# A change to a kernel

A Trainium2 kernel in raw Bass. Each change is traced through the code before it is run; then its result is given, and at the end why.

## The inputs

The reference program's inputs, by name, type and shape:

~~~text
x: float32 [4, 256, 64, 64]
L0_conv_Wq: float32 [32, 256]
L0_conv_Wk: float32 [32, 256]
L0_conv_Wv: float32 [256, 256]
L0_conv_Wo: float32 [256, 256]
L0_conv_gamma: float32 [1]
L1_conv_mag_w: float32 [256, 256]
L1_conv_mag_b: float32 [256]
L1_conv_phase_w: float32 [512, 512]
L1_conv_phase_b: float32 [512]
L1_conv_mag_gamma: float32 [256]
L1_conv_mag_beta: float32 [256]
L1_conv_mag_mean: float32 [256]
L1_conv_mag_var: float32 [256]
L1_conv_phase_gamma: float32 [512]
L1_conv_phase_beta: float32 [512]
L1_conv_phase_mean: float32 [512]
L1_conv_phase_var: float32 [512]
L1_conv_alpha: float32 [1]
~~~

## The kernel

This version passes the check below. Parts that the changes do not touch are left out, as marked.

~~~python
import concourse.bass as bass
from concourse import mybir
from contextlib import ExitStack
B, C, HW = 4, 256, 64 * 64
DQK = 32
CT = C // 128
CH = 512
NCH = HW // CH
MT = HW // 128
SUB = CH // 128
ALL = B * NCH
ROWS, WID = CH // 64, 64
LOWN = CH // 4
SCALE = DQK ** -0.5
EPS = 1e-5
SHIFT = 9.0
EVEN_FIRST = NCH // 2 + 1
UW = C + 1
LEAD = 2
ROUND_X, ROUND_CONV, SCAN, NEGATIVE = 9, 14, 12, 26
DOUBLE = (8, 10, 13, 15, 17, 24, 27)
MAXIMA = [(j, m) for j in range(SUB) for m in range(NCH)]
class Plan:
    def __init__(self, steps, before=None):
        self.numbered, self.number = {}, {}
        for t, tasks in sorted(steps.items()):
            self.numbered[t] = [(len(self.number) + i, task) for i, task in enumerate(tasks)]
            self.number.update({task: n for n, task in self.numbered[t]})
        self.uses = len(self.number) // 2
        assert len(self.number) % 2 == 0
        kind, turns = before or (None, 0)
        self.first = kind.first + turns if kind else 0
        self.start = kind.start + kind.uses * turns if kind else 0
def steps_with_maxima(steps):
    left = list(MAXIMA)
    for t in range(4, 29):
        for _ in range(2 if t in DOUBLE else 1):
            steps.setdefault(t, []).append(("max",) + left.pop(0))
    assert not left
    steps[29] = [("negmax",)]
    return steps
FULL = Plan(steps_with_maxima({0: [("kq",), ("u", 0)], 2: [("u", 1)], 5: [("y", 0)], 6: [("y", 1)], 19: [("low", 0)],
                               20: [("low", 1)], 21: [("high", 0)], 23: [("high", 1)]}))
LAST = Plan(steps_with_maxima({4: [("y", 0)], 5: [("y", 1)], 19: [("low", 0, 1)], 21: [("high", 0)], 23: [("high", 1)]}),
            before=(FULL, ALL - NCH))
FINAL = Plan({4: [("y", 0)], 5: [("y", 1)], 19: [("low", 0)], 20: [("low", 1)], 21: [("high", 0)], 23: [("high", 1)]},
             before=(LAST, NCH - 1))
TAIL = Plan({0: [("y", 0), ("y", 1), ("low", 0), ("low", 1), ("high", 0), ("high", 1)]}, before=(FINAL, 1))
MAXIMA_BY_KEYS = [(j, m) for m in range(NCH) for j in range(SUB)]
FIRST = [("wu", 0), ("wu", 1)] + [("max",) + jm for jm in MAXIMA_BY_KEYS] + [("negmax",)]
def attention_conv(nc, x, wqk, wv, wo, phase_w, mag_w, params, gamma, alpha, out, q_dram):
    f32, f32r, f16 = mybir.dt.float32, mybir.dt.float32r, mybir.dt.float16
    ALU, ACT, AX = mybir.AluOpType, mybir.ActivationFunctionType, mybir.AxisListType
# ... lines 54 to 57 left out
    with ctx:
        def sb(name, shape, dt=f32):
            return ctx.enter_context(nc.sbuf_tensor(name, shape, dt))
        def sem(name):
            return ctx.enter_context(nc.semaphore(name))
# ... lines 63 to 66 left out
        wkq = [sb(f"wkq{i}", [128, CT, 4 * DQK], f32r) for i in range(2)]
        wu = [sb(f"wu{i}", [128, CT, C], f32r) for i in range(2)]
        wp = [sb(f"wp{i}", [128, 2 * CT, C], f32r) for i in range(2)]
        wm = [sb(f"wm{i}", [128, CT, C], f32r) for i in range(2)]
        ident = sb("ident", [128, 128])
        par = sb("par", [128, 5, 2, CT])
        var = sb("var", [128, 2, CT])
        half = sb("half", [128, 2, CT])
        spare = sb("spare", [128, 4])
        quarter = sb("quarter", [128, 1])
        rstd = sb("rstd", [128, 2, CT])
        bnA = sb("bnA", [128, 2, CT])
        bnB = sb("bnB", [128, 2, CT])
        al1 = sb("al1", [128, 1])
# ... lines 81 to 89 left out
        xb, xr, xs = sb("xb", [128, CT, CH]), sb("xr", [128, CT, CH]), sb("xs", [128, CT, CH])
        xbh, xbl = sb("xbh", [128, CT, CH], f32r), sb("xbl", [128, CT, CH], f32r)
# ... lines 92 to 112 left out
        wraw_p = high[:, :, :, :].rearrange("p t r w -> p (t r w)").rearrange("p (t n) -> p t n", n=C)
        wraw_m = p32[:, 0, :].rearrange("p (t n) -> p t n", n=C)
        wraw_v = p32[:, 1, :].rearrange("p (t n) -> p t n", n=C)
        wraw_o = on[:, 0:CT, :]
        wraw_qk = on[:, CT:2 * CT, 0:2 * DQK]
        x0 = [buf.bitcast(f32)[:, 0:HW].rearrange("p (i t n) -> p i t n", t=CT, n=CH)
              for buf in (ul[1][:, :, :].rearrange("p m n -> p (m n)"), uh_flat[1][:, :])]
        odd_hi, odd_lo = [buf[:, :, 1:ROWS + 1, :].rearrange("p t r w -> p t (r w)") for buf in (hh, hl)]
        O = [ctx.enter_context(nc.psum_tensor(f"O{i}", [128, 512], f32)) for i in range(SUB)]
        S = [ctx.enter_context(nc.psum_tensor(f"S{i}", [128, 512], f32)) for i in range(2)]
        M = [ctx.enter_context(nc.psum_tensor(f"M{i}", [128, 512], f32)) for i in range(2)]
        PK = [[O[0], O[1], O[2]], [O[3], S[0], S[1]]]
        w_loaded, par_loaded = sem("w_loaded"), sem("par_loaded")
        x0_loaded = [sem(f"x0_loaded{c}") for c in range(NCH)]
        scan_loaded, scanned = [sem("scan_even_loaded"), sem("scan_odd_loaded")], sem("scanned")
        xb_loaded, xr_loaded, xs_loaded = sem("xb_loaded"), sem("xr_loaded"), sem("xs_loaded")
        x_hi, x_split = [sem("even_hi"), sem("odd_hi")], [sem("even_split"), sem("odd_split")]
        qsave_ready, qsave_free, qraw_loaded, qst_ready = sem("qsave_ready"), sem("qsave_free"), sem("qraw_loaded"), sem("qst_ready")
        consts, pool_step = sem("consts"), sem("pool_step")
        w_hi, w_split, wu_hi = sem("w_hi"), sem("w_split"), sem("wu_hi")
        bound, reduced, sstep, scaled, dstep = sem("bound"), sem("reduced"), sem("sstep"), sem("scaled"), sem("dstep")
        var_ready, bn_ready = sem("var_ready"), sem("bn_ready")
        proj_filled, proj_hi, proj_free = sem("proj_filled"), sem("proj_hi"), sem("proj_free")
# ... lines 136 to 147 left out
        low4_ready, rstd_ready, banks_set, pmax_reduced = sem("low4_ready"), sem("rstd_ready"), sem("banks_set"), sem("pmax_reduced")
        FB = (len(FIRST) + 1) // 2, len(FIRST) // 2
        def use(plan, g, n):
            return plan.uses * g + (FB[n % 2] + plan.start - plan.uses * plan.first + n // 2)
        def emptied(eng, plan, g, *tasks):
            for task in tasks:
                n = plan.number[task]
                eng.wait_ge(m_free[n % 2], use(plan, g, n) + 1)
        def kind_of(plan, kind):
            return [task for task in plan.number if task[0] == kind]
# ... lines 158 to 171 left out
        HR = ROWS // 2
        def rows(buf, t, r):
            return buf[:, t, :, :].rearrange("p (h two) (w s) -> p two h w s", two=2, s=2)[:, r]
        def spread(buf, t):
            return buf[:, t, :].rearrange("p (h w a) -> p h w a", h=HR, a=1).to_broadcast([128, HR, WID // 2, 2])
# ... lines 177 to 195 left out
        def low_conv_in(eng, ops, g):
            eng.wait_ge(hh_ready, g + 1)
            for t in range(CT):
                for r in (0, HR):
                    ops.tensor_tensor(hl[:, t, 1 + r:1 + r + HR, :], high[:, t, r:r + HR, :],
                                            hh[:, t, 1 + r:1 + r + HR, :].bitcast(f32), ALU.subtract)
            ops.tensor_tensor(hl[:, :, 0, :], high[:, :, ROWS - 1, :], hh[:, :, 0, :].bitcast(f32), ALU.subtract)
            ops.tensor_tensor(ll[:, :, :], low[:, :, :], lh[:, :, :].bitcast(f32), ALU.subtract).then_inc(conv_in, 1)
        block = ctx.enter_context(nc.Block())
        @block.sync
        def _(sp):
            sp.dma_start(wraw_v, wv.rearrange("(t p) n -> p t n", p=128)).then_inc(w_loaded, 16)
            sp.dma_start(wraw_o, wo.rearrange("(t p) n -> p t n", p=128)).then_inc(w_loaded, 16)
            sp.dma_start(wraw_qk, wqk.rearrange("(t p) n -> p t n", p=128)).then_inc(w_loaded, 16)
            for c in range(2):
                sp.dma_start(x0[c % 2][:, c // 2], x_v[0, c]).then_inc(x0_loaded[c], 16)
            sp.dma_start(wraw_p, phase_w.rearrange("(t p) n -> p t n", p=128)).then_inc(w_loaded, 16)
            sp.dma_start(wraw_m, mag_w.rearrange("(t p) n -> p t n", p=128)).then_inc(w_loaded, 16)
            sp.dma_start(par[:, :, :, :], params).then_inc(par_loaded, 16)
            sp.dma_start(gam[:, :], gamma.partition_broadcast(128)).then_inc(par_loaded, 16)
            sp.dma_start(al1[:, :], alpha.partition_broadcast(128)).then_inc(par_loaded, 16)
            for c in range(2, NCH):
                sp.dma_start(x0[c % 2][:, c // 2], x_v[0, c]).then_inc(x0_loaded[c], 16)
            sp.dma_start(xb[:, :, :], x_v[1, 0]).then_inc(xb_loaded, 16)
            def fetch_q(slot):
                for s in range(3):
                    src = q_dram[slot] if isinstance(slot, int) else q_dram[slot].rearrange("k q n -> (k q) n")
                    sp.dma_start(qraw[s * DQK:(s + 1) * DQK, :], src).then_inc(qraw_loaded, 16)
            for c in range(2):
                sp.dma_start((xr, xs)[c % 2][:, :, :], x_v[1, c]).then_inc(scan_loaded[c % 2], 16)
            for c in range(NCH):
                sp.wait_ge(qsave_ready, c + 1)
# ... lines 228 to 273 left out
        def _(pe):
            def wide(bank, stat, mov, last=None):
                products = [(a, b) for pa, pb in ((0, 0), (0, 1), (1, 0)) for a, b in zip(stat[pa], mov[pb])]
                for i, (a, b) in enumerate(products):
                    ins = nc.tensor.matmul(bank, a, b, start=(i == 0), stop=(i == len(products) - 1))
                return ins
            def project_kq(bank, xs):
                return wide(bank[:, :], [[wkq[v][:, t, :] for t in range(CT)] for v in range(2)],
                            [[xs[v][:, t, :] for t in range(CT)] for v in range(2)])
            def project_u(bank, xs, half_i):
                for m in range(2):
                    px = slice((2 * half_i + m) * 128, (2 * half_i + m + 1) * 128)
                    ins = wide(bank[:, m * C:(m + 1) * C], [[xs[v][:, t, px] for t in range(CT)] for v in range(2)],
                               [[wu[v][:, t, :] for t in range(CT)] for v in range(2)])
                return ins
            def transposed(bank, h):
                for j in range(SUB):
                    ins = nc.tensor.transpose(bank[:, j * 128:(j + 1) * 128], on[:, j, h * 128:(h + 1) * 128], ident[:, :])
                return ins
            def low_conv(bank, *tiles):
                for i, o in enumerate(tiles):
                    ins = wide(bank[:, i * LOWN:(i + 1) * LOWN],
                               [[wm[v][:, t, o * 128:(o + 1) * 128] for t in range(CT)] for v in range(2)],
                               [[(lh, ll)[v][:, t, :] for t in range(CT)] for v in range(2)])
                return ins
            def high_conv(bank, oh):
                return wide(bank[:, :], [[wp[v][:, s * CT + t, oh * 128:(oh + 1) * 128] for s in range(2) for t in range(CT)]
                                         for v in range(2)],
                            [[(hh, hl)[v][:, t, 1 - s:1 - s + ROWS, :].rearrange("p r w -> p (r w)")
                              for s in range(2) for t in range(CT)] for v in range(2)])
            def max_scores(bank, j, keys_at):
                return nc.tensor.matmul(bank[:, :], qst[:, j * 128:(j + 1) * 128], kst[0:96, keys_at],
                                        start=True, stop=True)
            def negmax_rows(bank):
                for j in range(SUB):
                    ins = nc.tensor.transpose(bank[:, j * 128:(j + 1) * 128],
                                              nmax[:, j:j + 1].to_broadcast([128, 128]), ident[:, :])
                return ins
            pe.wait_ge(w_loaded, 5 * 16)
            pe.wait_ge(consts, 1)
            for n in range(2):
                for t in range(CT):
                    ins = nc.tensor.matmul(M[n][:, 0:C], wraw_v[:, t, n * 128:(n + 1) * 128],
                                           wraw_o[:, t, :], start=(t == 0), stop=(t == CT - 1))
                ins.then_inc(m_filled[n], 1)
            nc.tensor.transpose(O[0][:, 0:128], ident[:, :], ident[:, :]).then_inc(pv_done, 1)
            pe.wait_ge(w_split, 1)
            for n in range(CT):
                pe.wait_ge(m_free[n], 1)
            def first_max(m, j):
                n = 2 + j
                pe.wait_ge(m_free[n % 2], SUB // 2 * m + n // 2)
                max_scores(M[n % 2], j, ds(m * CH, CH)).then_inc(m_filled[n % 2], 1)
            def first_projections(i, s, xs, with_maxima):
                m = 2 * i + s - 2
                pe.wait_ge(x_split[s], i + 1)
                pe.wait_ge(proj_free, 6 * i + 3 * s + 1)
                project_kq(PK[s][0], xs).then_inc(proj_filled, 1)
                if with_maxima:
                    first_max(m, 0)
                    first_max(m, 1)
                for hf in range(2):
                    project_u(PK[s][1 + hf], xs, hf).then_inc(proj_filled, 1)
                    if with_maxima:
                        first_max(m, 2 + hf)
            FIRST_X = ((0, (xbh, xbl)), (1, (odd_hi, odd_lo)))
            for s, xs in FIRST_X:
                first_projections(0, s, xs, False)
            pe.wait_ge(qst_ready, 1)
            with pe.Fori(1, NCH // 2) as i:
                for s, xs in FIRST_X:
                    first_projections(i, s, xs, True)
            pe.wait_ge(proj_free, 4 + 3 * NCH)
            for m in (NCH - 2, NCH - 1):
                for j in range(SUB):
                    first_max(m, j)
            n = len(FIRST) - 1
            pe.wait_ge(m_free[n % 2], n // 2)
            pe.wait_ge(nmax_ready, 1)
            negmax_rows(M[n % 2]).then_inc(m_filled[n % 2], 1)
            pe.wait_ge(m_free[0], FB[0])
            def scores(g, parity, t):
                if t >= LEAD:
                    pe.wait_ge(probs_ready, MT * g + t - 1)
                at = parity * HW + t * 128
                nc.tensor.matmul(S[t % 2][:, :], kst[:, at:at + 128], qcur[:, :],
                                 start=True, stop=True).then_inc(s_filled, 1)
            def tasks(g, plan, keys_next, t):
                for n, task in plan.numbered.get(t, []):
                    kind = task[0]
                    bank = M[n % 2]
                    pe.wait_ge(m_free[n % 2], use(plan, g, n))
                    if kind in ("kq", "u"):
                        pe.wait_ge(x_split[0], EVEN_FIRST + g)
                        ins = project_kq(bank, (xbh, xbl)) if kind == "kq" else project_u(bank, (xbh, xbl), task[1])
                    elif kind == "y":
                        pe.wait_ge(on_ready, g + 2)
                        ins = transposed(bank, task[1])
                    elif kind == "low":
# ... lines 373 to 414 left out
            for n, task in TAIL.numbered[0]:
                pe.wait_ge(m_free[n % 2], use(TAIL, ALL, n))
                if task[0] == "y":
                    pe.wait_ge(on_ready, ALL + 2)
                    ins = transposed(M[n % 2], task[1])
                elif task[0] == "low":
                    pe.wait_ge(conv_in, ALL + 1)
                    ins = low_conv(M[n % 2], *task[1:])
                else:
                    ins = high_conv(M[n % 2], task[1])
                ins.then_inc(m_filled[n % 2], 1)
        @block.scalar
        def _(act):
            act.wait_ge(w_loaded, 5 * 16)
            for s in range(4):
                src = slice(DQK, 2 * DQK) if s < 3 else slice(0, DQK)
                nc.scalar.activation(wkq[0][:, :, s * DQK:(s + 1) * DQK], wraw_qk[:, :, src], ACT.Copy)
            nc.scalar.activation(wp[0][:, :, :], wraw_p, ACT.Copy)
            nc.scalar.activation(wm[0][:, :, :], wraw_m, ACT.Copy).then_inc(w_hi, 1)
            for n in range(CT):
                act.wait_ge(m_filled[n], 1)
                nc.scalar.activation(wu[0][:, n, :], M[n][:, 0:C], ACT.Copy).then_inc(wu_hi, 1)
            for s, hi in ((0, xbh[:, :, :]), (1, odd_hi)):
                act.wait_ge(x0_loaded[s], 16)
                nc.scalar.activation(hi, x0[s][:, 0], ACT.Copy).then_inc(x_hi[s], 1)
            act.wait_ge(scaled, 1)
            for c in range(2, NCH):
                act.wait_ge(x0_loaded[c], 16)
            def take_projections(i, s):
                filled = 6 * i + 3 * s
                act.wait_ge(proj_filled, filled + 1)
                nc.scalar.activation(kst[0:96, ds((2 * i + s) * CH, CH)], PK[s][0][0:96, :], ACT.Copy).then_inc(proj_hi, 1)
                act.wait_ge(qsave_free, 16 * (2 * i + s + 1))
                nc.scalar.activation(qsave[96:128, :], PK[s][0][96:128, :], ACT.Copy).then_inc(qsave_ready, 1)
                for hf in range(2):
                    act.wait_ge(proj_filled, filled + 2 + hf)
                    nc.scalar.activation(uh[0][:, ds((2 * i + s) * SUB + 2 * hf, 2), 0:C],
                                         PK[s][1 + hf][:, :].rearrange("p (m n) -> p m n", n=C),
                                         ACT.Copy, scale=uscale[0][:, 0:1]).then_inc(proj_hi, 1)
            FIRST_HI = ((0, xbh[:, :, :]), (1, odd_hi))
            for s, hi in FIRST_HI:
                take_projections(0, s)
                nc.scalar.activation(hi, x0[s][:, 1], ACT.Copy).then_inc(x_hi[s], 1)
            act.wait_ge(qraw_loaded, 16 * 3)
            nc.scalar.activation(qst[:, :], qraw[:, :], ACT.Copy).then_inc(q_hi, 1)
            with act.Fori(1, NCH // 2 - 1) as i:
                for s, hi in FIRST_HI:
                    take_projections(i, s)
                    nc.scalar.activation(hi, x0[s][:, ds(i + 1, 1)].rearrange("p i t n -> p (i t) n"), ACT.Copy).then_inc(x_hi[s], 1)
            take_projections(NCH // 2 - 1, 0)
            act.wait_ge(xb_loaded, 16)
            nc.scalar.activation(xbh[:, :, :], xb[:, :, :], ACT.Copy).then_inc(x_hi[0], 1)
            take_projections(NCH // 2 - 1, 1)
            act.wait_ge(bn_ready, 1)
            act.wait_ge(banks_set, 1)
            def copy_out(g, j):
                if j < SUB - 1:
                    act.wait_ge(o_done, (SUB - 1) * g + j + 1)
                else:
                    act.wait_ge(pv_done, MT * g + 1)
                act.wait_ge(on_ready, g + 1)
                nc.scalar.activation(oraw[:, j, :], O[j][:, 0:UW], ACT.Copy).then_inc(o02_out, 1)
            def probabilities(g, t):
                act.wait_ge(s_filled, MT * g + t + 1)
                if t >= 4:
                    act.wait_ge(pv_done, MT * g + t - 2)
                nc.scalar.activation(ph[:, t % 4, :], S[t % 2][:, :], ACT.Exp, scale=SCALE)
                if t >= 2:
                    act.wait_ge(lo_ready, MT * g + t - 1)
                nc.scalar.activation(p32[:, t % 2, :], S[t % 2][:, :], ACT.Exp, scale=SCALE).then_inc(probs_ready, 1)
            def take(bank, task, g, parity, c):
                kind = task[0]
                if kind == "kq":
                    nc.scalar.activation(kst[0:96, ds(c * CH + (1 - parity) * HW, CH)], bank[0:96, :], ACT.Copy).then_inc(k_hi, 1)
                    act.wait_ge(qsave_free, 16 * (NCH + g + 1))
                    nc.scalar.activation(qsave[96:128, :], bank[96:128, :], ACT.Copy).then_inc(qsave_ready, 1)
                elif kind == "u":
                    nc.scalar.activation(uh[1 - parity][:, ds(c * SUB + 2 * task[1], 2), 0:C],
                                         bank[:, :].rearrange("p (m n) -> p m n", n=C),
                                         ACT.Copy, scale=uscale[1 - parity][:, 0:1]).then_inc(u_hi, 1)
            def norm_low(bank, g, tiles, free):
                act.wait_ge(out_ready, g + 1)
                for i, o in enumerate(tiles):
                    ins = nc.scalar.activation(zlow[:, o, :], bank[:, i * LOWN:(i + 1) * LOWN], ACT.Identity,
                                               scale=bnA[:, 0, o:o + 1], bias=bnB[:, 0, o:o + 1])
                ins.then_inc(free, 1)
            def norm_high(bank, g, o, free):
                act.wait_ge(out_stored, 16 * g + 16)
                nc.scalar.activation(z[:, o, :], bank[:, :], ACT.Identity, scale=bnA[:, 1, o:o + 1],
                                     bias=bnB[:, 1, o:o + 1]).then_inc(free, 1)
            def round_conv(g):
                act.wait_ge(high_ready, g + 2)
                nc.scalar.activation(hh[:, :, 1:ROWS + 1, :], high[:, :, :, :], ACT.Copy)
                nc.scalar.activation(hh[:, :, 0, :], high[:, :, ROWS - 1, :], ACT.Copy)
                nc.scalar.activation(lh[:, :, :], low[:, :, :], ACT.Copy).then_inc(hh_ready, 1)
# ... lines 510 to 538 left out
            def before_image(image, parity):
                act.wait_ge(scaled, image + 2)
# ... lines 541 to 552 left out
        def _(dve):
            chain = [0]
            def done(ins):
                chain[0] += 1
                ins.then_inc(dstep, 1)
                dve.wait_ge(dstep, chain[0])
            nc.vector.memset(half[:, :, :], -0.5).then_inc(on_ready, 1)
            nc.vector.memset(quarter[:, :], 0.25).then_inc(out_stored, 16)
            nc.vector.memset(uh[0][:, :, C:C + 1], 1.0).then_inc(qsave_free, 16)
            nc.vector.memset(ogain[:, :], 1.0).then_inc(xs_scanned, 1)
            nc.vector.memset(spare[:, 3:4], 0.0).then_inc(o_done, SUB - 1)
            dve.wait_ge(consts, 1)
            done(nc.vector.tensor_tensor(prod[:, :], ident[:, 96:97], ident[:, 97:98], ALU.add))
            nc.vector.tensor_scalar(kst[96:128, :], ident[96:128, 0:1].to_broadcast([32, 2 * HW]), 0.0,
                                    prod[96:128, 0:1], ALU.mult, ALU.add)
            done(nc.vector.tensor_scalar(losel[:, :], ident[:, 96:97], 1.0, None, ALU.subtract))
            dve.wait_ge(par_loaded, 3 * 16)
            done(nc.vector.tensor_scalar(var[:, :, :], par[:, 4, :, :], EPS, None, ALU.add))
            nc.vector.tensor_scalar(al1[:, :], al1[:, :], 1.0, None, ALU.subtract).then_inc(var_ready, 1)
            dve.wait_ge(rstd_ready, 1)
            done(nc.vector.tensor_tensor(bnA[:, :, :], par[:, 1, :, :], rstd[:, :, :], ALU.mult))
            done(nc.vector.tensor_tensor(bnB[:, :, :], par[:, 0, :, :], par[:, 3, :, :], ALU.subtract))
            done(nc.vector.tensor_tensor(bnB[:, :, :], bnB[:, :, :], bnA[:, :, :], ALU.mult))
            nc.vector.tensor_tensor(bnB[:, :, :], bnB[:, :, :], par[:, 2, :, :], ALU.add).then_inc(bn_ready, 1)
            dve.wait_ge(w_hi, 1)
            for s in range(4):
                src = slice(DQK, 2 * DQK) if s < 3 else slice(0, DQK)
                cols = slice(s * DQK, (s + 1) * DQK)
                nc.vector.tensor_tensor(wkq[1][:, :, cols], wraw_qk[:, :, src], wkq[0][:, :, cols].bitcast(f32), ALU.subtract)
            nc.vector.tensor_tensor(wp[1][:, :, :], wraw_p, wp[0][:, :, :].bitcast(f32), ALU.subtract)
            nc.vector.tensor_tensor(wm[1][:, :, :], wraw_m, wm[0][:, :, :].bitcast(f32), ALU.subtract).then_inc(w_split, 1)
            for n in range(CT):
                dve.wait_ge(wu_hi, n + 1)
                nc.vector.tensor_reduce(bnd[:, 1 + n:2 + n], M[n][:, 0:C], AX.X, ALU.max, apply_absolute_value=True)
                nc.vector.tensor_tensor(wu[1][:, n, :], M[n][:, 0:C], wu[0][:, n, :].bitcast(f32),
                                        ALU.subtract).then_inc(m_free[n], 1)
            def scan(at, xs, counted):
                nc.vector.tensor_reduce(at, xs.rearrange("p t n -> p (t n)"), AX.X, ALU.max,
                                        apply_absolute_value=True).then_inc(counted, 1)
            def find_scale(image, parity):
                nc.vector.tensor_reduce(bnd[:, 0:1], amax[:, parity, :], AX.X, ALU.max).then_inc(bound, 1)
                dve.wait_ge(reduced, image + 1)
                nc.vector.tensor_tensor(prod[:, :], bndall[:, 1:2], bndall[:, 2:3], ALU.max).then_inc(sstep, 1)
                dve.wait_ge(sstep, 3 * image + 1)
                nc.vector.tensor_tensor(prod[:, :], prod[:, :], bndall[:, 0:1], ALU.mult).then_inc(sstep, 1)
                dve.wait_ge(sstep, 3 * image + 2)
                nc.vector.tensor_scalar(prod[:, :], prod[:, :], C / 2.0 ** 15, 1e-30, ALU.mult, ALU.max).then_inc(sstep, 1)
                dve.wait_ge(sstep, 3 * image + 3)
                gain = ogain[:, ds(image, 1)]
                nc.vector.tensor_tensor(gain, prod[:, :], gam[:, :], ALU.mult)
                nc.vector.reciprocal(uscale[parity][:, :], prod[:, :]).then_inc(scaled, 1)
            def split_x(s, lo, xs, hi, count):
                dve.wait_ge(x_hi[s], count)
                nc.vector.tensor_tensor(lo, xs, hi.bitcast(f32), ALU.subtract).then_inc(x_split[s], 1)
            for c in range(NCH):
                dve.wait_ge(x0_loaded[c], 16)
                scan(amax[:, 0, c:c + 1], x0[c % 2][:, c // 2], scanned0)
                if c == 1:
                    split_x(0, xbl[:, :, :], x0[0][:, 0], xbh[:, :, :], 1)
                    split_x(1, odd_lo, x0[1][:, 0], odd_hi, 1)
            dve.wait_ge(scanned0, NCH)
            find_scale(0, 0)
            def take_projection(i, s, step):
                dve.wait_ge(proj_hi, 6 * i + 3 * s + step + 1)
                if step == 0:
                    keys = kst[32:64, ds((2 * i + s) * CH, CH)]
                    nc.vector.tensor_tensor(keys, PK[s][0][32:64, :], keys.bitcast(f32), ALU.subtract).then_inc(proj_free, 1)
                else:
                    tiles = ds((2 * i + s) * SUB + 2 * (step - 1), 2)
                    nc.vector.scalar_tensor_tensor(ul[0][:, tiles, :], PK[s][step][:, :].rearrange("p (m n) -> p m n", n=C),
                                                   uscale[0][:, 0:1], uh[0][:, tiles, 0:C], ALU.mult, ALU.subtract)\
                        .then_inc(proj_free, 1)
            def low_q(count):
                dve.wait_ge(q_hi, count)
                nc.vector.tensor_tensor(qst[64:96, :], qraw[64:96, :], qst[64:96, :].bitcast(f32),
                                        ALU.subtract).then_inc(qst_ready, 1)
            def partial_max(bank, j, m, free):
                nc.vector.tensor_reduce(pmax[:, j, ds(m, 1)], bank[:, :], AX.X, ALU.max).then_inc(free, 1)
            def maxima(count):
                nc.vector.tensor_reduce(nmax[:, :], pmax[:, :, :], AX.X, ALU.max, negate=True).then_inc(pmax_reduced, 1)
                dve.wait_ge(pmax_reduced, count)
                nc.vector.tensor_scalar(nmax[:, :], nmax[:, :], SHIFT / SCALE, None, ALU.add).then_inc(nmax_ready, 1)
            def finish_q(bank, count, free):
                dve.wait_ge(nhi_ready, count)
                nc.vector.tensor_copy(qcur[0:96, :], qst[:, :].bitcast(f32))
                nc.vector.scalar_tensor_tensor(qcur[96:128, :], nhi[96:128, :].bitcast(f32), losel[96:128, 0:1],
                                               bank[96:128, :], ALU.mult, ALU.add).then_inc(free, 1)
            def scan_next(i, s):
                dve.wait_ge(scan_loaded[s], (i + 1) * 16)
                scan(amax[:, 1, ds(2 * i + s, 1)], (xr, xs)[s][:, :, :], scanned)
            nc.vector.memset(spare[:, 2:3], 0.0).then_inc(proj_free, 4)
            def first_max(m, j):
                n = 2 + j
                dve.wait_ge(m_filled[n % 2], SUB // 2 * m + n // 2 + 1)
                partial_max(M[n % 2], j, m, m_free[n % 2])
            def first_chunk(i, s):
                for step in range(3):
                    take_projection(i, s, step)
                    for j in ((0, 1), (2,), (3,))[step]:
                        first_max(2 * i + s - 2, j)
            for s in range(2):
                for step in range(3):
# ... lines 655 to 657 left out
            with dve.Fori(1, NCH // 2) as i:
                for s in range(2):
                    first_chunk(i, s)
                    scan_next(i, s)
            dve.wait_ge(proj_free, 4 + 3 * NCH)
            nc.vector.memset(uh[1][:, :, C:C + 1], 1.0)
            for j in range(SUB):
# ... lines 665 to 676 left out
            def copy_out(g, j):
                if j < SUB - 1:
                    dve.wait_ge(o_done, (SUB - 1) * g + j + 1)
                else:
                    dve.wait_ge(pv_done, MT * g + 1)
                dve.wait_ge(on_ready, g + 1)
                nc.vector.tensor_copy(oraw[:, j, :], O[j][:, 0:UW]).then_inc(o13_out, 1)
            def normalise(g):
                dve.wait_ge(o02_out, 2 * g + 2)
                dve.wait_ge(o13_out, 2 * g + 2)
                nc.vector.reciprocal(rs[:, :], oraw[:, :, C]).then_inc(rs_step, 1)
                dve.wait_ge(rs_step, 2 * g + 1)
                gain = ogain[:, B - 1:B] if isinstance(g, int) else ogain[:, ds((g + (ALL - 1)) % ALL // NCH, 1)]
                nc.vector.tensor_tensor(rs[:, :], rs[:, :], gain.to_broadcast([128, SUB]), ALU.mult).then_inc(rs_step, 1)
                dve.wait_ge(rs_step, 2 * g + 2)
                for j in range(SUB):
                    ins = nc.vector.tensor_scalar(on[:, j, :], oraw[:, j, 0:C], rs[:, j:j + 1], None, ALU.mult)
                ins.then_inc(on_ready, 1)
            def low_probabilities(g, t):
                dve.wait_ge(probs_ready, MT * g + t + 1)
                nc.vector.tensor_tensor(pl[:, t % 4, :], p32[:, t % 2, :], ph[:, t % 4, :], ALU.subtract).then_inc(lo_ready, 1)
            def add_residual(bank, g, h, free):
                if h == 0:
                    dve.wait_ge(xr_loaded, 16 * g + 16)
                    dve.wait_ge(high_ready, g + 1)
                nc.vector.tensor_tensor(y[:, h, :, :].rearrange("p r w -> p (r w)"), bank[:, :], xr[:, h, :],
                                        ALU.add).then_inc(free, 1)
            def negative_parts(plan, g):
                emptied(dve, plan, g, *kind_of(plan, "low"))
                nc.vector.tensor_scalar(zlneg[:, :, :], zlow[:, :, :], 0.0, al1[:, 0:1], ALU.min, ALU.mult)
                emptied(dve, plan, g, *kind_of(plan, "high"))
                nc.vector.tensor_scalar(zneg[:, :, :], z[:, :, :], 0.0, al1[:, 0:1], ALU.min, ALU.mult).then_inc(zneg_ready, 1)
# ... lines 709 to 753 left out
            def before_image(image, parity):
                dve.wait_ge(xs_scanned, image * NCH + 1)
                find_scale(image + 1, 1 - parity)
# ... lines 757 to 769 left out
            for o in range(CT):
                emptied(dve, TAIL, ALL, ("high", o))
                nc.vector.tensor_scalar(zneg[:, o, :], z[:, o, :], 0.0, al1[:, 0:1], ALU.min, ALU.mult).then_inc(zneg_ready, 1)
                dve.wait_ge(zneg_ready, ALL + 2 + o)
                nc.vector.tensor_tensor(z[:, o, :], z[:, o, :], zneg[:, o, :], ALU.add).then_inc(prelu_ready, 1)
                dve.wait_ge(prelu_ready, ALL + 2 + o)
                zr = z[:, o, :].rearrange("p (h two w s) -> p two h w s", h=HR, two=2, s=2)
# ... lines 777 to 780 left out
        def _(pool):
            nc.gpsimd.memset(ident[:, :], 0.0).then_inc(pool_step, 1)
            pool.wait_ge(pool_step, 1)
            nc.gpsimd.affine_select(out=ident[:, :], in_=ident[:, :], compare_op=ALU.not_equal, fill=1.0, base=0,
                                    pattern=[[-1, 128]], channel_multiplier=1).then_inc(consts, 1)
            nc.gpsimd.memset(spare[:, 0:1], 0.0).then_inc(out_ready, 1)
            nc.gpsimd.memset(spare[:, 1:2], 0.0).then_inc(high_ready, 1)
            pool.wait_ge(var_ready, 1)
            nc.gpsimd.tensor_tensor(rstd[:, :, :], var[:, :, :], half[:, :, :], ALU.pow).then_inc(rstd_ready, 1)
            def low_x(s, lo, xs, hi, count):
                pool.wait_ge(x_hi[s], count)
                for t in range(CT):
                    for px in (slice(0, CH // 2), slice(CH // 2, CH)):
                        ins = nc.gpsimd.tensor_tensor(lo[:, t, px], xs[:, t, px], hi[:, t, px].bitcast(f32), ALU.subtract)
                ins.then_inc(x_split[s], 1)
            def low_x0(c):
                s = c % 2
                xs = x0[s][:, c // 2] if c < NCH else xb[:, :, :]
                low_x(s, (xbl[:, :, :], odd_lo)[s], xs, (xbh[:, :, :], odd_hi)[s], c // 2 + 1)
            def reduce_bound(image):
                pool.wait_ge(bound, image + 1)
                nc.gpsimd.tensor_tensor(bndspare[:, :], bnd[:, 0:1], bnd[:, 0:1], ALU.add)
                nc.gpsimd.partition_all_reduce(bndall[:, :], bnd[:, :], 128, bass.bass_isa.ReduceOp.max).then_inc(reduced, 1)
            reduce_bound(0)
            for c in range(2, NCH + 1):
                low_x0(c)
            def add_up(g):
                pool.wait_ge(zneg_ready, g + 1)
                nc.gpsimd.tensor_tensor(zlow[:, :, :], zlow[:, :, :], zlneg[:, :, :], ALU.add)
                for t in range(CT):
                    for px in (slice(0, CH // 2), slice(CH // 2, CH)):
                        ins = nc.gpsimd.tensor_tensor(z[:, t, px], z[:, t, px], zneg[:, t, px], ALU.add)
                ins.then_inc(prelu_ready, 1)
                pool.wait_ge(prelu_ready, g + 1)
                for t in range(CT):
                    zr = z[:, t, :].rearrange("p (h two w s) -> p two h w s", h=HR, two=2, s=2)
                    for r in range(2):
                        ins = nc.gpsimd.tensor_tensor(zr[:, r], zr[:, r], spread(zlow, t), ALU.add)
                ins.then_inc(out_ready, 1)
            def turn(g, parity, c, plan, scans):
                split_frequencies(pool, nc.gpsimd, plan, g)
                if plan is FULL:
                    low_x(0, xbl, xb, xbh, g + EVEN_FIRST + 1)
                low_conv_in(pool, nc.gpsimd, g)
                add_up(g)
            turns(pool, turn, lambda image, parity: reduce_bound(image + 1))
def kernel(**inputs):
# ... lines 828 to 845 left out
    for name, v in laid.items():
        v = np.ascontiguousarray(v)
        arrays[f"in_{name}"] = v
        args.append(nc.dram_tensor(f"in_{name}", v.shape, mybir.dt.from_np(v.dtype), kind="ExternalInput").ap())
    args.append(nc.dram_tensor("out_y", (B, C, HW), mybir.dt.float32, kind="ExternalOutput").ap())
    args.append(nc.dram_tensor("q_scratch", (NCH, DQK, CH), mybir.dt.float32, kind="Internal").ap())
# ... lines 852 to 855 left out
~~~

## The check

Each version is built for the chip and then run in the instruction-level simulator with its race detector on. The run must end, and the outputs must be finite and agree with the reference within bounds. A version can fail by a data race, a semaphore race, a deadlock, NaN or inf, wrong values, a read of memory that it has not written, or a refusal by the build. The simulator fills memory that was never written with NaN and refuses most reads of bytes that still belong to an earlier tile.

## Change 1, to the kernel above

~~~diff
--- before.py
+++ after.py
@@ -122,14 +122,15 @@
         S = [ctx.enter_context(nc.psum_tensor(f"S{i}", [128, 512], f32)) for i in range(2)]
         M = [ctx.enter_context(nc.psum_tensor(f"M{i}", [128, 512], f32)) for i in range(2)]
         PK = [[O[0], O[1], O[2]], [O[3], S[0], S[1]]]
-        w_loaded, par_loaded = sem("w_loaded"), sem("par_loaded")
+        w_loaded, conv_w_loaded, par_loaded = sem("w_loaded"), sem("conv_w_loaded"), sem("par_loaded")
         x0_loaded = [sem(f"x0_loaded{c}") for c in range(NCH)]
         scan_loaded, scanned = [sem("scan_even_loaded"), sem("scan_odd_loaded")], sem("scanned")
         xb_loaded, xr_loaded, xs_loaded = sem("xb_loaded"), sem("xr_loaded"), sem("xs_loaded")
         x_hi, x_split = [sem("even_hi"), sem("odd_hi")], [sem("even_split"), sem("odd_split")]
         qsave_ready, qsave_free, qraw_loaded, qst_ready = sem("qsave_ready"), sem("qsave_free"), sem("qraw_loaded"), sem("qst_ready")
         consts, pool_step = sem("consts"), sem("pool_step")
-        w_hi, w_split, wu_hi = sem("w_hi"), sem("w_split"), sem("wu_hi")
+        conv_w_split = sem("conv_w_split")
+        w_hi, conv_w_hi, w_split, wu_hi = sem("w_hi"), sem("conv_w_hi"), sem("w_split"), sem("wu_hi")
         bound, reduced, sstep, scaled, dstep = sem("bound"), sem("reduced"), sem("sstep"), sem("scaled"), sem("dstep")
         var_ready, bn_ready = sem("var_ready"), sem("bn_ready")
         proj_filled, proj_hi, proj_free = sem("proj_filled"), sem("proj_hi"), sem("proj_free")
@@ -209,11 +210,11 @@
             sp.dma_start(wraw_qk, wqk.rearrange("(t p) n -> p t n", p=128)).then_inc(w_loaded, 16)
             for c in range(2):
                 sp.dma_start(x0[c % 2][:, c // 2], x_v[0, c]).then_inc(x0_loaded[c], 16)
-            sp.dma_start(wraw_p, phase_w.rearrange("(t p) n -> p t n", p=128)).then_inc(w_loaded, 16)
-            sp.dma_start(wraw_m, mag_w.rearrange("(t p) n -> p t n", p=128)).then_inc(w_loaded, 16)
             sp.dma_start(par[:, :, :, :], params).then_inc(par_loaded, 16)
             sp.dma_start(gam[:, :], gamma.partition_broadcast(128)).then_inc(par_loaded, 16)
             sp.dma_start(al1[:, :], alpha.partition_broadcast(128)).then_inc(par_loaded, 16)
+            sp.dma_start(wraw_p, phase_w.rearrange("(t p) n -> p t n", p=128)).then_inc(conv_w_loaded, 16)
+            sp.dma_start(wraw_m, mag_w.rearrange("(t p) n -> p t n", p=128)).then_inc(conv_w_loaded, 16)
             for c in range(2, NCH):
                 sp.dma_start(x0[c % 2][:, c // 2], x_v[0, c]).then_inc(x0_loaded[c], 16)
             sp.dma_start(xb[:, :, :], x_v[1, 0]).then_inc(xb_loaded, 16)
@@ -309,7 +310,7 @@
                     ins = nc.tensor.transpose(bank[:, j * 128:(j + 1) * 128],
                                               nmax[:, j:j + 1].to_broadcast([128, 128]), ident[:, :])
                 return ins
-            pe.wait_ge(w_loaded, 5 * 16)
+            pe.wait_ge(w_loaded, 3 * 16)
             pe.wait_ge(consts, 1)
             for n in range(2):
                 for t in range(CT):
@@ -317,7 +318,7 @@
                                            wraw_o[:, t, :], start=(t == 0), stop=(t == CT - 1))
                 ins.then_inc(m_filled[n], 1)
             nc.tensor.transpose(O[0][:, 0:128], ident[:, :], ident[:, :]).then_inc(pv_done, 1)
-            pe.wait_ge(w_split, 1)
+            pe.wait_ge(w_split, 4)
             for n in range(CT):
                 pe.wait_ge(m_free[n], 1)
             def first_max(m, j):
@@ -334,8 +335,9 @@
                     first_max(m, 1)
                 for hf in range(2):
                     project_u(PK[s][1 + hf], xs, hf).then_inc(proj_filled, 1)
-                    if with_maxima:
-                        first_max(m, 2 + hf)
+                if with_maxima:
+                    first_max(m, 2)
+                    first_max(m, 3)
             FIRST_X = ((0, (xbh, xbl)), (1, (odd_hi, odd_lo)))
             for s, xs in FIRST_X:
                 first_projections(0, s, xs, False)
@@ -351,6 +353,7 @@
             pe.wait_ge(m_free[n % 2], n // 2)
             pe.wait_ge(nmax_ready, 1)
             negmax_rows(M[n % 2]).then_inc(m_filled[n % 2], 1)
+            pe.wait_ge(conv_w_split, CT)
             pe.wait_ge(m_free[0], FB[0])
             def scores(g, parity, t):
                 if t >= LEAD:
@@ -425,27 +428,29 @@
                 ins.then_inc(m_filled[n % 2], 1)
         @block.scalar
         def _(act):
-            act.wait_ge(w_loaded, 5 * 16)
+            act.wait_ge(w_loaded, 3 * 16)
             for s in range(4):
                 src = slice(DQK, 2 * DQK) if s < 3 else slice(0, DQK)
-                nc.scalar.activation(wkq[0][:, :, s * DQK:(s + 1) * DQK], wraw_qk[:, :, src], ACT.Copy)
-            nc.scalar.activation(wp[0][:, :, :], wraw_p, ACT.Copy)
-            nc.scalar.activation(wm[0][:, :, :], wraw_m, ACT.Copy).then_inc(w_hi, 1)
+                nc.scalar.activation(wkq[0][:, :, s * DQK:(s + 1) * DQK], wraw_qk[:, :, src], ACT.Copy).then_inc(w_hi, 1)
             for n in range(CT):
                 act.wait_ge(m_filled[n], 1)
                 nc.scalar.activation(wu[0][:, n, :], M[n][:, 0:C], ACT.Copy).then_inc(wu_hi, 1)
             for s, hi in ((0, xbh[:, :, :]), (1, odd_hi)):
                 act.wait_ge(x0_loaded[s], 16)
                 nc.scalar.activation(hi, x0[s][:, 0], ACT.Copy).then_inc(x_hi[s], 1)
-            act.wait_ge(scaled, 1)
+            act.wait_ge(conv_w_loaded, 2 * 16)
+            nc.scalar.activation(wp[0][:, :, :], wraw_p, ACT.Copy)
+            nc.scalar.activation(wm[0][:, :, :], wraw_m, ACT.Copy).then_inc(conv_w_hi, 1)
             for c in range(2, NCH):
                 act.wait_ge(x0_loaded[c], 16)
-            def take_projections(i, s):
+            def take_projections(i, s, first=False):
                 filled = 6 * i + 3 * s
                 act.wait_ge(proj_filled, filled + 1)
                 nc.scalar.activation(kst[0:96, ds((2 * i + s) * CH, CH)], PK[s][0][0:96, :], ACT.Copy).then_inc(proj_hi, 1)
                 act.wait_ge(qsave_free, 16 * (2 * i + s + 1))
                 nc.scalar.activation(qsave[96:128, :], PK[s][0][96:128, :], ACT.Copy).then_inc(qsave_ready, 1)
+                if first:
+                    act.wait_ge(scaled, 1)
                 for hf in range(2):
                     act.wait_ge(proj_filled, filled + 2 + hf)
                     nc.scalar.activation(uh[0][:, ds((2 * i + s) * SUB + 2 * hf, 2), 0:C],
@@ -453,7 +458,7 @@
                                          ACT.Copy, scale=uscale[0][:, 0:1]).then_inc(proj_hi, 1)
             FIRST_HI = ((0, xbh[:, :, :]), (1, odd_hi))
             for s, hi in FIRST_HI:
-                take_projections(0, s)
+                take_projections(0, s, first=(s == 0))
                 nc.scalar.activation(hi, x0[s][:, 1], ACT.Copy).then_inc(x_hi[s], 1)
             act.wait_ge(qraw_loaded, 16 * 3)
             nc.scalar.activation(qst[:, :], qraw[:, :], ACT.Copy).then_inc(q_hi, 1)
@@ -465,6 +470,7 @@
             act.wait_ge(xb_loaded, 16)
             nc.scalar.activation(xbh[:, :, :], xb[:, :, :], ACT.Copy).then_inc(x_hi[0], 1)
             take_projections(NCH // 2 - 1, 1)
+            act.wait_ge(conv_w_split, CT)
             act.wait_ge(bn_ready, 1)
             act.wait_ge(banks_set, 1)
             def copy_out(g, j):
@@ -560,27 +566,18 @@
             nc.vector.memset(quarter[:, :], 0.25).then_inc(out_stored, 16)
             nc.vector.memset(uh[0][:, :, C:C + 1], 1.0).then_inc(qsave_free, 16)
             nc.vector.memset(ogain[:, :], 1.0).then_inc(xs_scanned, 1)
+            nc.vector.memset(spare[:, 2:3], 0.0).then_inc(proj_free, 4)
             nc.vector.memset(spare[:, 3:4], 0.0).then_inc(o_done, SUB - 1)
             dve.wait_ge(consts, 1)
             done(nc.vector.tensor_tensor(prod[:, :], ident[:, 96:97], ident[:, 97:98], ALU.add))
             nc.vector.tensor_scalar(kst[96:128, :], ident[96:128, 0:1].to_broadcast([32, 2 * HW]), 0.0,
                                     prod[96:128, 0:1], ALU.mult, ALU.add)
             done(nc.vector.tensor_scalar(losel[:, :], ident[:, 96:97], 1.0, None, ALU.subtract))
-            dve.wait_ge(par_loaded, 3 * 16)
-            done(nc.vector.tensor_scalar(var[:, :, :], par[:, 4, :, :], EPS, None, ALU.add))
-            nc.vector.tensor_scalar(al1[:, :], al1[:, :], 1.0, None, ALU.subtract).then_inc(var_ready, 1)
-            dve.wait_ge(rstd_ready, 1)
-            done(nc.vector.tensor_tensor(bnA[:, :, :], par[:, 1, :, :], rstd[:, :, :], ALU.mult))
-            done(nc.vector.tensor_tensor(bnB[:, :, :], par[:, 0, :, :], par[:, 3, :, :], ALU.subtract))
-            done(nc.vector.tensor_tensor(bnB[:, :, :], bnB[:, :, :], bnA[:, :, :], ALU.mult))
-            nc.vector.tensor_tensor(bnB[:, :, :], bnB[:, :, :], par[:, 2, :, :], ALU.add).then_inc(bn_ready, 1)
-            dve.wait_ge(w_hi, 1)
+            dve.wait_ge(w_hi, 4)
             for s in range(4):
                 src = slice(DQK, 2 * DQK) if s < 3 else slice(0, DQK)
                 cols = slice(s * DQK, (s + 1) * DQK)
-                nc.vector.tensor_tensor(wkq[1][:, :, cols], wraw_qk[:, :, src], wkq[0][:, :, cols].bitcast(f32), ALU.subtract)
-            nc.vector.tensor_tensor(wp[1][:, :, :], wraw_p, wp[0][:, :, :].bitcast(f32), ALU.subtract)
-            nc.vector.tensor_tensor(wm[1][:, :, :], wraw_m, wm[0][:, :, :].bitcast(f32), ALU.subtract).then_inc(w_split, 1)
+                nc.vector.tensor_tensor(wkq[1][:, :, cols], wraw_qk[:, :, src], wkq[0][:, :, cols].bitcast(f32), ALU.subtract).then_inc(w_split, 1)
             for n in range(CT):
                 dve.wait_ge(wu_hi, n + 1)
                 nc.vector.tensor_reduce(bnd[:, 1 + n:2 + n], M[n][:, 0:C], AX.X, ALU.max, apply_absolute_value=True)
@@ -601,17 +598,20 @@
                 gain = ogain[:, ds(image, 1)]
                 nc.vector.tensor_tensor(gain, prod[:, :], gam[:, :], ALU.mult)
                 nc.vector.reciprocal(uscale[parity][:, :], prod[:, :]).then_inc(scaled, 1)
-            def split_x(s, lo, xs, hi, count):
-                dve.wait_ge(x_hi[s], count)
-                nc.vector.tensor_tensor(lo, xs, hi.bitcast(f32), ALU.subtract).then_inc(x_split[s], 1)
             for c in range(NCH):
                 dve.wait_ge(x0_loaded[c], 16)
                 scan(amax[:, 0, c:c + 1], x0[c % 2][:, c // 2], scanned0)
-                if c == 1:
-                    split_x(0, xbl[:, :, :], x0[0][:, 0], xbh[:, :, :], 1)
-                    split_x(1, odd_lo, x0[1][:, 0], odd_hi, 1)
+            dve.wait_ge(par_loaded, 3 * 16)
             dve.wait_ge(scanned0, NCH)
             find_scale(0, 0)
+            dve.wait_ge(par_loaded, 3 * 16)
+            done(nc.vector.tensor_scalar(var[:, :, :], par[:, 4, :, :], EPS, None, ALU.add))
+            nc.vector.tensor_scalar(al1[:, :], al1[:, :], 1.0, None, ALU.subtract).then_inc(var_ready, 1)
+            dve.wait_ge(rstd_ready, 1)
+            done(nc.vector.tensor_tensor(bnA[:, :, :], par[:, 1, :, :], rstd[:, :, :], ALU.mult))
+            done(nc.vector.tensor_tensor(bnB[:, :, :], par[:, 0, :, :], par[:, 3, :, :], ALU.subtract))
+            done(nc.vector.tensor_tensor(bnB[:, :, :], bnB[:, :, :], bnA[:, :, :], ALU.mult))
+            nc.vector.tensor_tensor(bnB[:, :, :], bnB[:, :, :], par[:, 2, :, :], ALU.add).then_inc(bn_ready, 1)
             def take_projection(i, s, step):
                 dve.wait_ge(proj_hi, 6 * i + 3 * s + step + 1)
                 if step == 0:
@@ -640,7 +640,6 @@
             def scan_next(i, s):
                 dve.wait_ge(scan_loaded[s], (i + 1) * 16)
                 scan(amax[:, 1, ds(2 * i + s, 1)], (xr, xs)[s][:, :, :], scanned)
-            nc.vector.memset(spare[:, 2:3], 0.0).then_inc(proj_free, 4)
             def first_max(m, j):
                 n = 2 + j
                 dve.wait_ge(m_filled[n % 2], SUB // 2 * m + n // 2 + 1)
@@ -648,7 +647,7 @@
             def first_chunk(i, s):
                 for step in range(3):
                     take_projection(i, s, step)
-                    for j in ((0, 1), (2,), (3,))[step]:
+                    for j in ((0, 1), (), (2, 3))[step]:
                         first_max(2 * i + s - 2, j)
             for s in range(2):
                 for step in range(3):
@@ -785,8 +784,6 @@
                                     pattern=[[-1, 128]], channel_multiplier=1).then_inc(consts, 1)
             nc.gpsimd.memset(spare[:, 0:1], 0.0).then_inc(out_ready, 1)
             nc.gpsimd.memset(spare[:, 1:2], 0.0).then_inc(high_ready, 1)
-            pool.wait_ge(var_ready, 1)
-            nc.gpsimd.tensor_tensor(rstd[:, :, :], var[:, :, :], half[:, :, :], ALU.pow).then_inc(rstd_ready, 1)
             def low_x(s, lo, xs, hi, count):
                 pool.wait_ge(x_hi[s], count)
                 for t in range(CT):
@@ -801,7 +798,17 @@
                 pool.wait_ge(bound, image + 1)
                 nc.gpsimd.tensor_tensor(bndspare[:, :], bnd[:, 0:1], bnd[:, 0:1], ALU.add)
                 nc.gpsimd.partition_all_reduce(bndall[:, :], bnd[:, :], 128, bass.bass_isa.ReduceOp.max).then_inc(reduced, 1)
+            low_x0(0)
+            low_x0(1)
             reduce_bound(0)
+            pool.wait_ge(var_ready, 1)
+            nc.gpsimd.tensor_tensor(rstd[:, :, :], var[:, :, :], half[:, :, :], ALU.pow).then_inc(rstd_ready, 1)
+            pool.wait_ge(conv_w_hi, 1)
+            for i in range(CT):
+                for t in (2 * i, 2 * i + 1):
+                    nc.gpsimd.tensor_tensor(wp[1][:, t, :], wraw_p[:, t, :], wp[0][:, t, :].bitcast(f32), ALU.subtract)
+                nc.gpsimd.tensor_tensor(wm[1][:, i, :], wraw_m[:, i, :], wm[0][:, i, :].bitcast(f32),
+                                        ALU.subtract).then_inc(conv_w_split, 1)
             for c in range(2, NCH + 1):
                 low_x0(c)
             def add_up(g):
~~~

### Trace

1. Hunks in order.
 - New semaphores `conv_w_loaded`, `conv_w_split`, `conv_w_hi`.
 - SP: the `wraw_p` and `wraw_m` loads move behind the parameter loads and count on `conv_w_loaded`.
 - PE: waits become `w_loaded` 48 and `w_split` 4. `first_max(m, 2)` and `first_max(m, 3)` move behind both `project_u`. `conv_w_split >= CT` is waited on after `negmax_rows`.
 - ACT: four `w_hi` increments. The `wp[0]`, `wm[0]` copies move behind the first x roundings. `scaled` is waited on inside `take_projections(0, 0)`. `conv_w_split` is waited on before the main part.
 - DVE: the `proj_free` memset moves to the start, the batch-norm block moves behind `find_scale(0, 0)`, four `w_split` increments appear, and the `wp[1]`, `wm[1]` and `split_x` work goes. `first_chunk` takes maxima as `((0, 1), (), (2, 3))`.
 - Pool: `low_x0(0)`, `low_x0(1)` are added before `reduce_bound(0)`, the `rstd` power comes after it, then the convolution weight subtraction.

2. Does every weight load still land before use? Three DMAs now count on `w_loaded`: v, o and qk. Their total is 48, and both readers wait for `3 * 16`. The full sum can only be reached with all three landed. PE reads `wraw_v`, `wraw_o`; ACT reads `wraw_qk`; DVE reads `wraw_qk` after `w_hi` 4, hence after ACT's wait. `conv_w_loaded` totals 32, and ACT waits for `2 * 16` before reading `wraw_p`. Pool reads both raws after `conv_w_hi`, which sits behind that wait.

3. Are `wkq` and `wu` complete for the first projection? `w_hi` goes 1, 2, 3, 4 over s, and DVE waits for 4. `w_split` likewise reaches 4 before PE passes. `wu[0]`, `wu[1]` are covered by PE's `pe.wait_ge(m_free[n], 1)`, incremented by DVE after `wu_hi` n+1. No old wait on `w_hi` 1 or `w_split` 1 is left in the printed code.

4. First low parts. `low_x0(0)` gives s=0, count 1, and waits for `x_hi[0] >= 1`; `low_x0(1)` gives s=1, count 1. ACT rounded `x0[s][:, 0]` after `x0_loaded[s]`, so Pool inherits the load. It writes `xbl` and `odd_lo`, the targets `split_x` had, with one increment per call. PE waits for `x_split[s] >= 1`. Next, c=2 waits for `x_hi[0] >= 2`. ACT makes that rounding only after `proj_filled` 3, when PE has read `xbh` and `xbl`. No overwrite is early. Each of Pool's four pieces covers all partitions, and each Q7 core handles its own sixteen in order, so the last piece's increment covers the others.

5. Can the start lock up? Orders are:
 - DVE: w_split, wu, eight scans, `bound`, wait `reduced`, `scaled`, `var_ready`, wait `rstd_ready`, `bn_ready`, then the first `take_projection`.
 - Pool: x_hi 1 twice, wait `bound`, `reduced`, wait `var_ready`, `rstd_ready`, wait `conv_w_hi`, subtraction, c=2.
 - ACT: w_hi, wait `m_filled`, x_hi, wait `conv_w_loaded`, `conv_w_hi`, wait `proj_filled` 1, wait `scaled`.

 ACT reaches `x_hi` without Pool or the scale, and `conv_w_hi` needs only a DMA. Pool never waits for `var_ready` before giving `reduced`, and DVE gives `var_ready` only after `reduced`; the two match. PE needs `w_split`, `m_free`, `x_split` and `proj_free`, all given before any wait on `proj_hi`. No cycle forms.

6. Early `proj_free`. The memset gives 4 at the start of DVE. PE asks for 1 at (i=0, s=0) and 4 at (0, 1). At i=1, s=0 it asks for 7 = 4 + 3, which is chunk 0 drained; at i=3, s=1 it asks for 22 = 4 + 18, chunks 0 to 5 drained. Chunks 0 and 1 write PK banks with no previous reader; the dummy transpose into `O[0]` is PE's own. The banks carry no reader to protect.

7. Moving `scaled`. ACT's `kst[0:96]` and `qsave` writes do not read `uscale`. The first `uh[0]` copy does, and `if first: act.wait_ge(scaled, 1)` stands before it. Later calls follow on the same engine. DVE's first `uscale` read follows its own `reciprocal`, with the `rstd_ready` and `dstep` waits between them; `proj_hi` 2 also comes after ACT saw `scaled`. `find_scale` reads `gam`, and `par_loaded` 48 still precedes it.

8. The query save can now run before `scaled`, so the DMA into `qraw` can be earlier too. Do they overlap other live bytes? The declarations of `qsave` and `qraw` are left out; nothing printed places them over live data. The `qst` write still follows `scaled`.

9. Batch-norm block. `done` numbers its steps in tracing order, so the moved steps count on consistently. Pool reads `var` after `var_ready`; `done` held the `var` write complete. `half` was written by DVE's first memset. `al1` is completed by `var_ready`, then `rstd_ready` returns to DVE. ACT reads `bnA`, `bnB` only after `bn_ready`. `prod` is rewritten after the `losel` step, with its `kst` read earlier on the in-order DVE queue.

10. The maxima order. For m=0 PE wants `m_free` values 2m+1 = 1 on both banks for j=0, 1 and 2 for j=2, 3. DVE drains j=0, 1 in step 0, giving 2 on each bank. PE runs kq, j0, j1, u0, u1, j2, j3. DVE runs kq, j0, j1, u0, u1, j2, j3. The middle m=3 needs 7 and 8, from 2*3+1 and 2*3+2, and the last m=7 needs 15 and 16. DVE waits for `m_filled` 2m+n//2+1 in the same sequence. ACT empties u0 and u1 without the maxima, so step 2 cannot block.

11. Pool's convolution weights. `wraw_p` is `CT*ROWS*WID` = 1024 elements = four rows of 256, and t takes (0, 1), (2, 3). `wp[1]` has `2 * CT` = 4 rows; `wraw_m` has 512/256 = 2 rows for i. All operands are SBUF, legal for GpSimd; the f32r output form matches `low_x`. `conv_w_split` reaches CT = 2. The increment on `wm[1][:, 1]` follows all earlier pieces in each core's order.

12. Is the raw data overwritten while Pool reads it later than before? `wraw_m` is `p32[:, 0]`: ACT's first `probabilities` write follows `act.wait_ge(conv_w_split, CT)`. `wraw_p` is `high`: its first rewriting comes from `split_frequencies`, partly left out. The subtraction also precedes `low_x0(2)` on Pool, whose `x_split` feeds PE, then ACT, then DVE's `proj_free` total of 28. So DVE's unseen setup lines after that wait come after Pool's reads. PE's convolutions read `wp`, `wm` behind its own `conv_w_split` wait, which carries ACT's `conv_w_hi` too.

13. `x0` lies in `ul[1]` and `uh[1]`. DVE's memset of `uh[1]` waits for `proj_free` 28, which requires every chunk's `x_split`, Pool's new reads of chunks 0 and 1 included.

14. Weighing: the riskiest new access is Pool's late read of `wraw_m` in `p32`, closed by ACT's `act.wait_ge(conv_w_split, CT)`; the `high` alias is closed by the `x_split` chain. What remains open is the unseen placement of `qraw` and `qsave`. No fault was found in the printed lines, so the forecast is that the version passes.

Verdict before the run: it passes the check (chance of passing: 88 in 100).

### Result

The version passed the check.

## Why change 1 passed

A near version failed with a data race:

~~~text
RaceCondition: Single-core race (core 0)
READ(wkq0) without proper synchronization with prior op WRITE(wkq0) which is Activation instruction #2, but this READ is only synchronized with Activation instructions through #1.
Prior Instruction I-4515 : ACT Activation out=[dt.float32r@wkq0_set+32:[[256, 128], [128, 2], [1, 32]]] in=[dt.float32@on_set+544:[[1024, 128], [256, 2], [1, 32]], 0, 1, 0] func=ActivationFunctionType.Copy  update:S[w_hi]++1
[cut]
~~~

From that version to this one:

~~~diff
--- before.py
+++ after.py
@@ -574,5 +574,5 @@
                                     prod[96:128, 0:1], ALU.mult, ALU.add)
             done(nc.vector.tensor_scalar(losel[:, :], ident[:, 96:97], 1.0, None, ALU.subtract))
-            dve.wait_ge(w_hi, 1)
+            dve.wait_ge(w_hi, 4)
             for s in range(4):
                 src = slice(DQK, 2 * DQK) if s < 3 else slice(0, DQK)
~~~

The place that the near version breaks is the handover of the rounded key and query weights. In the old kernel `w_hi` was raised once, on the `wm[0]` copy, which follows all four `wkq[0]` copies in ACT's in-order queue, so `dve.wait_ge(w_hi, 1)` covered them. The change puts `.then_inc(w_hi, 1)` on each of the four copies. A count of 1 now proves only that s=0, columns 0 to 31, is finished. `dve.wait_ge(w_hi, 4)` stands before the subtractions that read `wkq[0]` and keeps them right.

The near version differs only by waiting for 1. Its message names a READ of `wkq0` against the ACT write at `wkq0_set+32`, which updates `S[w_hi]++1`. That is Activation #2, the s=1 copy, while the read is synchronised only through #1. The message does not print the reader; it is likely DVE's s=1 subtraction. The rule, that a wait proves completion only up to the increment it counts, comes from the code and the message.

The moved convolution weights are held by `pool.wait_ge(conv_w_hi, 1)`, and their consumer, PE, by its `conv_w_split` wait for `CT`; ACT's `conv_w_split` wait guards the reuse of `wraw_m` in `p32`. `uscale` is held by the wait on `scaled` before the first `uh[0]` copy. Removing any of these is not run, and the simulator's pass settles nothing about the chip.

The trace in hindsight. The forecast was right. Step 3 decided it: four increments, a wait for 4, and no old wait left. Step 5 has two false phrases. "ACT reaches `x_hi` without Pool" is wrong: ACT waits for `m_filled`, and PE fills those banks only after `pe.wait_ge(consts, 1)`, which Pool's `affine_select` raises. "`conv_w_hi` needs only a DMA" is wrong too: ACT must first pass `m_filled` and both `x0_loaded` waits. Pool raises `consts` before any of its own waits on ACT, so there is still no cycle. Step 8 rested on the left-out declarations of `qsave` and `qraw`, and step 12 partly on left-out DVE lines and `split_frequencies`; the pass shows no fault there in the simulated run.

To carry over. When one completion increment after a group of copies is split into one increment per copy, check that each waiter's count rises to the last copy it reads.
